# A change to a kernel

A Trainium2 kernel in raw Bass. Each change is traced through the code before it is run; then its result is given, and at the end why.

## The inputs

The reference program's inputs, by name, type and shape:

~~~text
x: float32 [3125, 256]
src: int32 [50000]
dst: int32 [50000]
edge_attr_64: float32 [50000, 64]
L0_gnn_W1: float32 [64, 256]
L0_gnn_b1: float32 [256]
L0_gnn_W2: float32 [256, 256]
L0_gnn_b2: float32 [256]
L0_gnn_U1: float32 [512, 256]
L0_gnn_c1: float32 [256]
L0_gnn_U2: float32 [256, 256]
L0_gnn_c2: float32 [256]
L0_mix_wq: float32 [256, 256]
L0_mix_wk: float32 [256, 256]
L0_mix_wv: float32 [256, 256]
L0_mix_wo: float32 [256, 256]
L0_mix_bo: float32 [256]
L0_mix_ln_k_g: float32 [64]
L0_mix_ln_k_b: float32 [64]
L0_mix_ln_v_g: float32 [64]
L0_mix_ln_v_b: float32 [64]
L0_ffn_gate_w: float32 [256, 16]
L0_ffn_gate_b: float32 [16]
L0_ffn_w1: float32 [16, 256, 512]
L0_ffn_w2: float32 [16, 256, 512]
L0_ffn_w3: float32 [16, 512, 256]
~~~

## The kernel

This version passes the check below. Parts that the changes do not touch are left out, as marked.

~~~python
import concourse.bass as bass
import concourse.mybir as mybir
from contextlib import ExitStack
f32 = mybir.dt.float32
f32r = mybir.dt.float32r
bf16 = mybir.dt.bfloat16
i32 = mybir.dt.int32
ALU = mybir.AluOpType
ACT = mybir.ActivationFunctionType
X = mybir.AxisListType.X
P = 128
N, D, E, RB = 3125, 256, 50000, 64
DC = D // P
NT = -(-N // P)
# ... lines 15 to 26 left out
NX, HF = 16, 512
HC = HF // P
SB = 256
CHUNKS = ((0, 6), (6, 12), (12, 16), (16, 20), (20, NT))
# ... lines 31 to 34 left out
TCUT = (0, 6, 12, 18, NT)
# ... lines 36 to 39 left out
KLAG = 9
KVCUT = (0, 6, 12, 18, 22, NT)
# ... lines 42 to 46 left out
NS = CAPB * SB // P
PARTS = ((0, 0), (0, 1), (1, 0))
EPS = 1e-5
MAGIC = 1597463007.0
# ... lines 51 to 72 left out
def gps_layer(nc, x_d, src_d, dst_d, first_d, rbf_d, W1_d, b1_d, W2_d, b2_d, U1_d, c1_d, U2_d, c2_d,
# ... lines 74 to 78 left out
    with ctx:
        def sb(name, shape, dt=f32):
            return ctx.enter_context(nc.sbuf_tensor(name, shape, dt))
        def sem(name):
            return ctx.enter_context(nc.semaphore(name))
        ident = sb("ident", [P, P])
        ones = sb("ones", [P, P])
        before = sb("before", [P, P])
# ... lines 87 to 110 left out
        rstd = sb("rstd", [P, NT])
        v_a = sb("v_a", [P, NT * 8])
        v_b = sb("v_b", [P, NT * 8])
        v_c = sb("v_c", [P, NT * 8])
        ssq = sb("ssq", [P, NT * 8])
        kvr = sb("kvr", [P, NT * 8])
        v_p = sb("v_p", [P, DC * 8])
        M = wkv[:, :, 0:D]
        big = sb("big", [P, NT * 2 * D])
        def part(mem, at, *shape):
            size = 1
            for n in shape:
                size *= n
            ap = mem[:, at:at + size]
            if len(shape) == 3:
                return ap.rearrange("p (a b c) -> p a b c", a=shape[0], b=shape[1])
            return ap if len(shape) == 1 else ap.rearrange("p (a b) -> p a b", a=shape[0])
        kvc = part(big, 0, NT, 2 * D)
        agg = part(big, 0, DC, AW)
        EV = DC * AW
        th = [part(big, EV + ET * D * i, ET, D) for i in range(2)]
        hgx = sb("hgx", [P, 2 * ET * D])
        r_v, r_u, r_w = (part(hgx, 1536 + 64 * i, 48) for i in range(3))
        xn = [sb(f"xn{i}", [P, D])[:, :] for i in range(2)] + [part(hgx, 512 + D * i, D) for i in range(2)]
        hg = [part(big, EV + ET * D * (2 + i), ET, D) for i in range(2)] + \
             [part(hgx, ET * D * i, ET, D) for i in range(2)]
        msg = [part(big, EV + ET * D * (4 + i), ET, D) for i in range(2)]
        fr = sb("fr", [P, 12 * 1024], f32r)
        h1s = [[part(fr, EG * DC * (2 * i + k), DC, EG) for k in range(2)] for i in range(2)]
        rbs = [part(fr, 4096 + EG * i, EG) for i in range(2)]
        W1s = [part(fr, 5120 + D * k, D) for k in range(2)]
        W2s = [part(fr, 5632 + DC * D * k, DC, D) for k in range(2)]
        U1s = [part(fr, 6656 + 1024 * k, 2 * DC, D) for k in range(2)]
        UMs = [part(fr, 8704 + 1024 * k, 2 * DC, D) for k in range(2)]
        xns = [[part(fr, 512 * (2 * i + k), DC, 2 * P) for k in range(2)] for i in range(2)]
        ags = [[part(fr, 2048 + 512 * (2 * i + k), DC, 2 * P) for k in range(2)] for i in range(2)]
        sts = [[part(fr, (4096, 10752)[i] + 512 * k, DC, 2 * P) for k in range(2)] for i in range(2)]
        ws = [[part(fr, 1024 * (2 * r + k), 4, D) for k in range(2)] for r in range(3)]
        xTs = [[part(fr, 6144 + 512 * (2 * i + k), DC, SB) for k in range(2)] for i in range(2)]
        hids = [[part(fr, 8192 + HC * SB * (2 * i + k), HC, SB) for k in range(2)] for i in range(2)]
        srcs = sb("srcs", [P, NG * ET], i32)
        dstf = sb("dstf", [P, NG * ET])
        rel = sb("rel", [P, NG * ET])
        dsti = rel[:, :].bitcast(i32)
# ... lines 155 to 160 stand in the diff
        below = rbf[0][:, 0:NG * ET]
        h1f = sb("h1f", [P, DC, EG])
        oh = [sb(f"oh{i}", [P, ET, FW]) for i in range(2)]
        idx = [sb(f"idx{i}", [P, ET], i32) for i in range(2)]
        sq = [h1f[:, i, :] for i in range(2)]
        oflat = [oh[i][:, :, :].rearrange("p s w -> p (s w)") for i in range(2)]
        xt2 = [oflat[i % 2][:, i // 2 * D:(i // 2 + 1) * D].rearrange("p (c q) -> p c q", c=DC) for i in range(4)]
        khs = [oflat[i][:, 0:2 * (P + 2)].rearrange("p (j c) -> p j c", j=2) for i in range(2)]
        vhs = [oflat[i][:, 2 * (P + 2):2 * (P + 2) + D] for i in range(2)]
        hflat = h1f[:, :, :].rearrange("p c e -> p (c e)")
        MX = EV + ET * D * 5
        kvt = part(big, MX, DC, P)
        kv_t = part(big, MX + 256, DC, P)
        kv_r = part(big, MX + 512, DC, P)
        A1 = part(big, MX + 512, DC, D)
        kv_s = v_b[:, 0:DC]
        sst = [part(hflat, 512 * i, DC, 2 * P) for i in range(2)]
        lg = part(big, EV, NT, NX)
        ohk = part(big, EV + 400, NT, 2, NX)
        t_b = part(big, EV + 1200, NT, 2, NX)
        me, cu = ([part(big, EV + 2000 + 448 * k + NX * (a + r), NX, b - a + 1)
                   for r, (a, b) in enumerate(zip(RCUT, RCUT[1:]))] for k in range(2))
        mask = [part(big, EV + 2896 + 112 * min(r, 1) * 1, NX, b - a + 1)
                for r, (a, b) in enumerate(((0, 6), (12, NT)))]
        t_a = part(big, EV + 3232, 8, NX)
        tcmp = part(big, EV + 3360, CAPB, NX)
        tops = part(big, EV + 4000, 2, NT)
        c_e = part(big, EV + 4064, NX)
        cend = part(big, EV + 4080, NX)
        off = part(big, EV + 4096, NX)
        texp_f = part(big, EV + 4112, CAPB)
        rank = part(big, EV + 4160, NT, 2).bitcast(i32)
        slo = part(big, EV + 4224, NT, 2).bitcast(i32)
        shi = part(big, EV + 4288, NT, 2).bitcast(i32)
        hsel = part(big, EV + 4352, NT, 2)
        hif = part(big, EV + 4416, NT, 2)
        nmr = part(big, EV + 4480, NT)
        marks = lambda mem, at, n: part(mem, at, n).bitcast(bf16)
        flat3 = lambda m: m[:, :, :].rearrange("p a b -> p (a b)")
        tB = [marks(mem, at, (b - a) * 2 * NS).rearrange("p (n v w) -> p n v w", v=2, w=NS)
              for (mem, at), a, b in zip(((flat3(U1), 0), (flat3(h1f), 0), (flat3(wkv), 0), (big, EV + 4608)),
                                         TCUT, TCUT[1:])]
        tE = [marks(mem, at, (b - a) * NS).rearrange("p (n w) -> p n w", w=NS)
              for (mem, at), a, b in zip(((rbf[0], 0), (rbf[1], 0), (big, EV + 5728), (oflat[1], 0)), TCUT, TCUT[1:])]
        c_i = sb("c_i", [P, NX], i32)
        texp = sb("texp", [P, CAPB], i32)
        lastp = sb("lastp", [P, 1], i32)
        wts = part(hgx, 64, NT, 2)
        exw = part(hgx, 128 + 3 * NS, NT)
        tab = part(hgx, 128, NS).bitcast(i32)
        dest = part(hgx, 128 + NS, NS).bitcast(i32)
        wslot = part(hgx, 128 + 2 * NS, NS)
        tf = [part(big, EV + 128 * i, NS) for i in range(2)]
        kth = part(big, EV + 256, NS, 2)
        w_own = part(hgx, 8, 2, 2)
        sloti = [part(big, EV + 448 + 96 * i, NS).bitcast(i32) for i in range(3)]
        upto = wq[:, 0, 0:P]
        wst = [[part(big, 1024 * (2 * r + i), 4, D) for i in range(2)] for r in range(3)]
        xfl = xnT[:, :, :].rearrange("p c n -> p (c n)")
        tA = [marks(xnT[:, k, :], 0, NT * P // 2).rearrange("p (t l) -> p t l", l=P) for k in range(2)]
        xs = [part(hgx, 512 + 2 * XW * i, 2, XW) for i in range(2)]
        gate = [part(xfl, 1024 + 512 * i, 512) for i in range(2)]
        hidf = [part(xfl, 2048 + 512 * i, 2, SB) for i in range(2)]
        ys = [part(xfl, 3072 + 512 * i, 2, D) for i in range(2)]
        ps = ctx.enter_context(nc.psum_tensor("ps", [P, 8, 512], f32))
        s_par = sem("params_in")
        s_wkv = sem("wkv_in")
        s_cen = sem("wkv_centred")
        s_x = [sem(f"x_in{i}") for i in range(len(XCUT))]
        s_cb = sem("node_biases_in")
        s_edge = sem("edge_tables_in")
        s_src = sem("src_in")
        s_const = sem("constants_made")
        s_pc = sem("pool_steps")
        s_xpad = sem("x_padding_zeroed")
        s_dve = sem("vector_steps")
        s_wsum = sem("wkv_heads_summed")
        s_left = sem("uncovered_marked")
        s_xn = sem("xn_made")
        s_xnst = [sem(f"xn_stored{i}") for i in range(XB)]
        s_tp = sem("xn_transposed")
        s_xt = sem("xt_copied")
        s_kv = sem("kv_projected")
# ... lines 244 to 249 stand in the diff
        s_mx = sem("mix_products")
        s_mv = sem("mix_vector")
        s_rbf = [sem(f"rbf_in{i}") for i in range(2)]
        s_whi = sem("edge_weights_high")
        s_wlow = sem("edge_weights_low")
        s_rhi = sem("rbf_high")
        s_rlo = sem("rbf_low")
        s_hhi = sem("edge_hidden_high")
        s_hlo = sem("edge_hidden_low")
        s_w1 = sem("edge_w1_done")
        s_silu = sem("edge_silu_done")
        s_w2 = sem("edge_w2_done")
        s_zb = sem("edge_bias_added")
        s_th = sem("edge_tanh_done")
        s_turn = sem("gather_turn")
        s_hg = [sem(f"src_rows_in{i}") for i in range(HB)]
        s_msg = sem("messages_made")
        s_sc = sem("messages_scattered")
        s_aggz = sem("aggregate_zeroed")
        s_agg = sem("window_added")
        s_cov = sem("uncovered_counted")
        s_flag = sem("flag_ready")
        s_gnn = sem("aggregate_done")
        s_xcb = sem("x_plus_biases")
        s_uhi = sem("update_weights_high")
        s_ulo = sem("update_weights_low")
        s_nhi = sem("node_operands_high")
        s_nlo = sem("node_operands_low")
        s_ux = sem("xn_parts_done")
        s_shi = sem("u1_silu_high")
        s_slo = sem("u1_silu_low")
        s_u1 = sem("u1_done")
        s_us = sem("u1_silu_done")
        s_uo = sem("u2_done")
        s_x1 = sem("x1_made")
        s_xn2 = sem("xn2_made")
        s_xn2st = [sem(f"xn2_stored{i}") for i in range(XN2B)]
        s_tp2 = sem("xn2_transposed")
        s_xt2 = sem("xt2_copied")
        s_lg = sem("logits_done")
        s_lgc = sem("logits_copied")
# ... lines 291 to 330 left out
        def _(sp):
            def row(ap, n, parts=P):
                return ap.rearrange("(a n) -> a n", a=1).to_broadcast([parts, n])
            for k, (a, b) in enumerate(zip(XCUT, XCUT[1:])):
# ... lines 335 to 338 left out
            sp.dma_start(basei[:, :], first_d.to_broadcast([P, NG])).then_inc(s_edge, 16)
# ... lines 340 to 375 left out
            for v in range(NB):
                for t in range(*XN2AT.get(v, (0, 0))):
                    store_xn2(t)
                for t0, end in CHUNKS:
                    if (end - 1) // 2 == v:
                        sp.wait_ge(s_x1, v + 3)
                        full = min(end, NT - 1)
                        sp.dma_start(out_d[t0 * P:full * P, :].rearrange("(t p) d -> p t d", p=P), x[:, t0:full, :])\
                            .then_inc(s_acc, 16)
                        if end == NT:
                            sp.dma_start(out_d[full * P:N, :], x[0:LAST, full, :]).then_inc(s_acc, 16)
            for t in range(*CHUNKS[-1]):
                store_xn2(t)
            sp.wait_ge(s_wt, 1)
            sp.dma_start(xn2_d[:, D:XW].rearrange("(t p) k -> p t k", p=P), wts).then_inc(s_wst, 16)
            sp.wait_ge(s_texp, 1)
            def load_w(i, p, first=False):
                e = sp.value_load(texp[0:1, ds(i, 1)], min_val=0, max_val=NX - 1)
                for r in range(3):
                    if not first:
                        sp.wait_ge(s_wlo[r], i - 1)
                    if r < 2:
                        for m, w_d in enumerate((w1_d, w2_d)):
                            sp.dma_start(wst[r][p][:, 2 * m:2 * m + 2, :],
                                         w_d[ds(e, 1), :, r * SB:(r + 1) * SB].rearrange("e (c p) h -> p (e c) h", p=P))\
                                .then_inc(s_win[r][p], 16)
                    else:
                        sp.dma_start(wst[r][p], w3_d[ds(e, 1), :, :].rearrange("e (c p) h -> p (e c) h", p=P))\
                            .then_inc(s_win[r][p], 16)
            load_w(0, 0, True)
            load_w(1, 1, True)
            sp.wait_ge(s_texp, 2)
            end = last_pair(sp, lastp)
            with sp.Fori(1, CAPB // 2) as j:
                with sp.If(end > j - 1):
                    load_w(j * 2, 0)
                    load_w(j * 2 + 1, 1)
            for p in range(2):
                sp.wait_ge(s_yst[p], 32 * end + 32)
            sp.sem_inc(s_out, 1)
            sp.wait_ge(s_out, 1)
        @block.gpsimd
        def _(pool):
            made = [0]
            def link(ins):
                made[0] += 1
                ins.then_inc(s_pc, 1)
                pool.wait_ge(s_pc, made[0])
            pool.memset(x[:, NT - 1, :], 0.0).then_inc(s_xpad, 1)
            link(pool.memset(ident[:, :], 0.0))
            link(pool.affine_select(out=ident[:, :], in_=ident[:, :], compare_op=ALU.not_equal, fill=1.0,
                                    base=0, pattern=[[-1, P]], channel_multiplier=1))
            link(pool.memset(ones[:, :], 1.0))
            link(pool.affine_select(out=before[:, :], in_=ones[:, :], compare_op=ALU.is_gt, fill=0.0,
# ... lines 430 to 435 stand in the diff
                           allow_small_or_imprecise_dtypes=True))
            link(pool.affine_select(out=valid[:, :], in_=ones[:, 0:1], compare_op=ALU.is_gt, fill=0.0,
                                    base=LAST, pattern=[[0, 1]], channel_multiplier=-1))
            for p in range(2):
                link(pool.memset(khs[p][:, :, P:P + 2], 1.0))
            link(pool.iota(spare[:, :], [[0, CAPB], [P, SB // P]], base=NP, channel_multiplier=1,
                           allow_small_or_imprecise_dtypes=True))
# ... lines 443 to 448 stand in the diff
            def scale_v(t):
                pool.wait_ge(s_kvr, t + 1)
                pool.wait_ge(s_khp, t + 1)
                pool.tensor_tensor(vhs[t % 2].rearrange("p (h d) -> p h d", d=HD),
                                   kvc[:, t, D:2 * D].rearrange("p (h d) -> p h d", d=HD),
                                   kvr[:, t * 8 + 4:t * 8 + 8].unsqueeze(2).to_broadcast([P, 4, HD]), ALU.mult)\
                    .then_inc(s_vh, 1)
            def centre_wkv():
                pool.wait_ge(s_wsum, 1)
                heads = wkv[:, :, :].rearrange("p c (h d) -> p (c h) d", d=HD)
                link(pool.tensor_scalar(v_p[:, :], v_p[:, :], 1.0 / HD, None, ALU.mult))
                pool.tensor_tensor(heads, heads, v_p[:, :].unsqueeze(2).to_broadcast([P, DC * 8, HD]), ALU.subtract)\
                    .then_inc(s_cen, 1)
            def edge_tables():
                pool.wait_ge(s_edge, 32)
                g = lambda ap: ap.rearrange("p (g s) -> p g s", s=ET)
                pool.tensor_copy(dstf[:, :], dsti)
                link(pool.tensor_copy(basef[:, :], basei[:, :]))
                link(pool.tensor_scalar(basef[:, :], basef[:, :], 0.0, float(AW - W), ALU.max, ALU.min))
                pool.tensor_copy(basei[:, :], basef[:, :])
                link(pool.tensor_tensor(g(rel[:, :]), g(dstf[:, :]),
                                        basef[:, :].unsqueeze(2).to_broadcast([P, NG, ET]), ALU.subtract))
                pool.tensor_scalar(cover, rel[:, :], 0.0, None, ALU.is_ge)
                link(pool.tensor_scalar(below, rel[:, :], float(W), None, ALU.is_lt))
                link(pool.tensor_tensor(cover, cover, below, ALU.mult))
            def edges_left():
                link(pool.tensor_scalar(dstf[:, :], dstf[:, :], 1.0, None, ALU.add))
                link(pool.tensor_tensor(cover, dstf[:, :], cover, ALU.mult))
                link(pool.tensor_tensor(dstf[:, :], dstf[:, :], cover, ALU.subtract))
                link(pool.tensor_scalar(dstf[:, :], dstf[:, :], -1.0, None, ALU.add))
                pool.tensor_scalar(cover, dstf[:, :], 0.0, None, ALU.is_ge)
                link(pool.tensor_scalar(below, dstf[:, :], float(N), None, ALU.is_lt))
                pool.tensor_tensor(cover, cover, below, ALU.mult).then_inc(s_left, 1)
            centre_wkv()
            pool.wait_ge(s_cb, 32)
            link(pool.tensor_tensor(cb[:, 0, :], cb[:, 0, :], cb[:, 1, :], ALU.add))
# ... lines 485 to 490 stand in the diff
                pool.wait_ge(s_xnst[p], 16 * ((NT + XB - 1 - p) // XB))
            pool.wait_ge(s_src, 16)
            def edges(n0):
                for i in range(NG):
                    pool.wait_ge(s_msg, n0 + max(i + 1, HB))
                    if type(n0) is not int:
                        pool.sem_inc(s_turn, 1)
                    for s in range(ET):
                        col = i * ET + s
                        pool.indirect_dma_start(hg[i % HB][:, s, :], None, xn_d[:, :],
                                                bass.IndirectOffsetOnAxis(srcs[:, col:col + 1], 0))\
                            .then_inc(s_hg[i % HB], 16)
            pool.wait_ge(s_kh, NT)
            pool.wait_ge(s_flag, 1)
            left = pool.value_load(flag[0:1, 0:1], min_val=0, max_val=E)
            edges(0)
            with pool.If(left > 0):
                with pool.Fori(0, NW) as w:
                    edges((w + 1) * NG)
            def node_low(v, q, n=2):
                for k, (halves, src) in enumerate(((xns[q], xnT), (ags[q], agg))):
                    pool.wait_ge(s_nhi, v * 2 + k + 1)
                    last = low([h[:, :, 0:n * P] for h in halves], src[:, :, ds(v * 2 * P, n * P)])
                last.then_inc(s_nlo, 1)
            def silu_low(v, q, n=2):
                pool.wait_ge(s_shi, v + 1)
                low([h[:, :, 0:n * P] for h in sts[q]], sst[q][:, :, 0:n * P]).then_inc(s_slo, 1)
            pool.sem_inc(s_slo, 2)
            for k in range(2):
                for q in range(2):
                    pool.wait_ge(s_nhi, 2 * k + q + 1)
                    low((xns, ags)[k][q], (xnT, agg)[k][:, :, q * 2 * P:(q + 1) * 2 * P])\
                        .then_inc((s_nxl, s_nlo)[k], 1)
            silu_low(0, 0)
            node_low(2, 0)
            with pool.Fori(0, NB // 2 - 2) as j:
                silu_low(j * 2 + 1, 1)
                node_low(j * 2 + 3, 1)
                silu_low(j * 2 + 2, 0)
                node_low(j * 2 + 4, 0)
            silu_low(NB - 4, 1)
            node_low(NB - 2, 1)
            silu_low(NB - 3, 0)
# ... lines 534 to 539 stand in the diff
            pool.wait_ge(s_tabi, 1)
            def gather_slots(i, p):
                pool.wait_ge(s_xsp, i + 1)
                pool.wait_ge(s_wsl, i + 1)
                if type(i) is int and i < 4:
                    at = tab[:, 2 * i:2 * i + 2]
                    pool.sem_inc(s_sidx, 1)
                else:
                    at = idx[p][:, 0:2]
                    pool.tensor_copy(at, tab[:, ds(i * 2, 2)]).then_inc(s_sidx, 1)
                    pool.wait_ge(s_tabi, 1)
                    pool.wait_ge(s_sidx, i + 1)
                for s in range(2):
                    pool.indirect_dma_start(xs[p][:, s, :], None, xn2_d[:, :],
                                            bass.IndirectOffsetOnAxis(at[:, s:s + 1], 0)).then_inc(s_xs[p], 16)
            def scatter_slots(i, jp, p):
                pool.wait_ge(s_tabi, 2)
                pool.tensor_copy(idx[p][:, 2:4], dest[:, ds(i * 2, 2)]).then_inc(s_didx, 1)
                pool.wait_ge(s_tabi, 2)
                pool.wait_ge(s_y, i + 3)
                if not (type(i) is int and i == 0):
                    pool.wait_ge(s_yst[1 - p], (jp + p) * 32)
                pool.wait_ge(s_didx, i + 3)
                pool.sem_inc(s_turn, 1)
                for s in range(2):
                    pool.indirect_dma_start(out_d[:, :], bass.IndirectOffsetOnAxis(idx[p][:, 2 + s:3 + s], 0),
                                            ys[p][:, s, :], None, bounds_check=N - 1, oob_is_err=False,
                                            compute_op=ALU.add).then_inc(s_yst[p], 16)
            pool.sem_inc(s_didx, 2)
            for i in range(4):
                gather_slots(i, i % 2)
            pool.wait_ge(s_texp, 2)
            end = last_pair(pool, lastp)
            pool.wait_ge(s_acc, 16 * (len(CHUNKS) + 1))
            gather_slots(4, 0)
            scatter_slots(0, 0, 0)
            gather_slots(5, 1)
            scatter_slots(1, 0, 1)
            with pool.Fori(3, CAPB // 2) as j:
                with pool.If(end > j - 1):
                    gather_slots(j * 2, 0)
                    scatter_slots(j * 2 - 4, j - 2, 0)
                    gather_slots(j * 2 + 1, 1)
                    scatter_slots(j * 2 - 3, j - 2, 1)
            for k in range(2):
                scatter_slots(end * 2 - 2 + 2 * k, end - 1 + k, 0)
                scatter_slots(end * 2 - 1 + 2 * k, end - 1 + k, 1)
        @block.scalar
        def _(act):
            def row(ap, n, parts=P):
                return ap.rearrange("(a n) -> a n", a=1).to_broadcast([parts, n])
# ... lines 591 to 603 left out
            def clear(u):
# ... lines 605 to 609 left out
                last = act.copy(big[:, a:b], before[:, 0:1].to_broadcast([P, b - a]))
# ... lines 611 to 614 left out
            for t in range(NT):
# ... lines 616 to 618 left out
                if t > KLAG:
                    clear(t - KLAG - 1)
# ... lines 621 to 698 left out
            def xn2(t):
                act.wait_ge(s_rs, next(k for k in range(len(CHUNKS)) if CHUNKS[k][1] > t) + 1)
# ... lines 701 to 703 left out
                act.activation(xn[t % XN2B], x[:, t, :], ACT.Identity, scale=rstd[:, t:t + 1], bias=nmr[:, t:t + 1])                    .then_inc(s_xn2, 1)
# ... lines 705 to 790 left out
                hid_high(i, p, 0)
                if last:
                    w3_high(i, j, p)
                    silu_g(i, 1)
                    hid_high(i, p, 1)
                    copy_y(i - 1, jn - 1, 1 - p)
                    return
                w_high(2, i, j, p, first=(type(i) is int and i == 0))
                if not (type(i) is int and i == 0):
                    copy_y(i - 1, jn - 1, 1 - p)
                silu_g(i, 1)
                hid_high(i, p, 1)
                if not last:
                    w_high(1, i + 1, jn, 1 - p)
            w_high(0, 0, 0, 0, True)
            slots_high(0, 0)
            w_high(1, 0, 0, 0, True)
            block_steps(0, 0, 0, 0)
            block_steps(1, 0, 1, 1)
            block_steps(2, 1, 0, 1)
            block_steps(3, 1, 1, 2)
            act.wait_ge(s_texp, 2)
            end = last_pair(act, lastp)
            with act.Fori(2, CAPB // 2 - 1) as j:
                with act.If(end > j):
                    block_steps(j * 2, j, 0, j)
                    block_steps(j * 2 + 1, j, 1, j + 1)
            block_steps(end * 2, end, 0, end)
            block_steps(end * 2 + 1, end, 1, end + 1, last=True)
            copy_y(end * 2 + 1, end, 1)
        @block.vector
        def _(dve):
            made = [0]
            def link(ins):
                made[0] = made[0] + 1
                ins.then_inc(s_dve, 1)
                dve.wait_ge(s_dve, made[0])
            def rsqrt(y, v, a, b):
                link(dve.tensor_scalar(a.bitcast(i32), v.bitcast(i32), 1, None, ALU.arith_shift_right))
                link(dve.tensor_scalar(y.bitcast(i32), a.bitcast(i32), -1.0, MAGIC, ALU.mult, ALU.add))
                for _ in range(3):
# ... lines 832 to 841 stand in the diff
            def moments(t):
                return dve.bn_aggr(mv[:, t, :], st6[:, t, :])
            def make_xn(t, nb, ready, stored, used):
                if t >= nb:
                    dve.wait_ge(stored[t % nb], t // nb * 16)
                    dve.wait_ge(used, t - nb + 3)
                dve.tensor_scalar(xn[t % nb], x[:, t, :], mv[:, t, 0:1], rstd[:, t:t + 1],
                                  ALU.subtract, ALU.mult).then_inc(ready, 1)
            def sum_sq(t, p):
                dve.wait_ge(s_kvd, t + 3)
                dve.tensor_reduce(ssq[:, t * 8:t * 8 + 8], sq[p].rearrange("p (h d) -> p h d", d=HD), X, ALU.add)\
                    .then_inc(s_sq, 1)
            def kv_batch(k):
                a, b = KVCUT[k], KVCUT[k + 1]
                return a, b, kvr[:, a * 8:b * 8], r_v[:, 0:(b - a) * 8], r_u[:, 0:(b - a) * 8], r_w[:, 0:(b - a) * 8]
            def kv_seed(k):
# ... lines 858 to 872 stand in the diff
                dve.tensor_tensor(khs[p][:, :, 0:P].rearrange("p j (h d) -> p j h d", d=HD),
                                  kvc[:, t, 0:D].rearrange("p (j h d) -> p j h d", j=2, d=HD),
                                  kvr[:, t * 8:t * 8 + 4].rearrange("p (j h) -> p j h", j=2).unsqueeze(3)
                                  .to_broadcast([P, 2, 2, HD]), ALU.mult).then_inc(s_kh, 1)
            def rbf_low(n0, i, p):
                dve.wait_ge(s_rhi, n0 + i + 1)
                q = slice(RB, P)
                dve.tensor_tensor(rbs[p][q, :], rbf[p][q, :], rbs[p][q, :].bitcast(f32), ALU.subtract)\
                    .then_inc(s_rlo, 1)
            def h1_low(n0, i, p):
                dve.wait_ge(s_hhi, n0 + i + 1)
                dve.tensor_tensor(h1s[p][1], h1f[:, :, :], h1s[p][0].bitcast(f32), ALU.subtract).then_inc(s_hlo, 1)
            dve.sem_inc(s_sq, 2)
            dve.sem_inc(s_rlo, 2)
            dve.sem_inc(s_hlo, 1)
            dve.sem_inc(s_zb, 4)
            dve.sem_inc(s_msg, HB)
            dve.sem_inc(s_agg, 2)
            dve.wait_ge(s_const, 1)
            def get_x(t):
                if t in XCUT:
                    dve.wait_ge(s_x[XCUT.index(t)], 16)
                return stats(t)
            for t in range(4):
                last = get_x(t)
            dve.wait_ge(s_wkv, 16)
            dve.tensor_reduce(v_p[:, :], wkv[:, :, :].rearrange("p c (h d) -> p (c h) d", d=HD), X, ALU.add)\
                .then_inc(s_wsum, 1)
            link(last)
            for t in range(4):
                last = moments(t)
            link(last)
            layer_stats(0, 4)
            for t in range(3):
                make_xn(t, XB, s_xn, s_xnst, s_tp)
            def weights_low():
                dve.wait_ge(s_whi, 2)
                dve.tensor_tensor(W1s[1], W1[:, :], W1s[0].bitcast(f32), ALU.subtract)
                dve.tensor_tensor(W2s[1], W2[:, :, :], W2s[0].bitcast(f32), ALU.subtract).then_inc(s_wlow, 1)
            def rows(a, b):
                for u in range(a, b):
                    last = get_x(u)
                link(last)
                for u in range(a, b):
                    last = moments(u)
                link(last)
            for t in range(NT + KLAG):
                if t + 3 < NT:
                    if t + 3 == 4:
                        layer_stats(4, 6)
                    if t + 3 == 10:
                        layer_stats(10, NT - 10)
                    make_xn(t + 3, XB, s_xn, s_xnst, s_tp)
                if t == 0:
                    rows(4, 10)
                if 2 <= t < NT + 2:
# ... lines 929 to 937 stand in the diff
                    rows(10 + 5 * (t - 1) // 2, 10 + 5 * t // 2)
                if t == 14:
                    dve.wait_ge(s_left, 1)
                    dve.tensor_reduce(left_p[:, :], cover, X, ALU.add).then_inc(s_cov, 1)
                if t == 19:
                    dve.wait_ge(s_cov, 2)
                    dve.tensor_copy(flag[:, :], ps[:, 7, 0:1]).then_inc(s_flag, 1)
                if t == NT + 3:
                    weights_low()
                if t == NT + 5:
                    rbf_low(0, 0, 0)
                    rbf_low(0, 1, 1)
            h1_low(0, 0, 0)
            def mix_kv():
                dve.wait_ge(s_kh, NT)
                dve.wait_ge(s_vh, NT)
                link(dve.memset(kvt, 0.0))
                dve.wait_ge(s_mx, 1)
                both = lambda ap: ap.unsqueeze(1).to_broadcast([P, DC, P])
                dve.tensor_copy(kv_s, ps[:, 4:6, P:P + 1].rearrange("p c n -> p (c n)"))
                dve.tensor_tensor(kv_t, ps[:, 4:6, 0:P], both(kgb[:, 0, :]), ALU.mult)
                link(dve.tensor_tensor(kv_r, ps[:, 6, 0:D].rearrange("p (c n) -> p c n", c=DC), both(kgb[:, 0, :]), ALU.mult))
                for c in range(DC):
                    dve.scalar_tensor_tensor(kv_t[:, c, :], kgb[:, 1, :], kv_s[:, c:c + 1], kv_t[:, c, :], ALU.mult, ALU.add)
                link(dve.scalar_tensor_tensor(kv_r, both(kgb[:, 1, :]), float(N), kv_r, ALU.mult, ALU.add))
                link(dve.tensor_scalar(kv_t, kv_t, vgb[:, 0:1], None, ALU.mult))
                for c in range(DC):
                    for h in range(2):
                        q = slice(h * HD, (h + 1) * HD)
                        last = dve.scalar_tensor_tensor(kvt[q, c, q], kv_r[q, c, q], vgb[q, 1:2], kv_t[q, c, q],
                                                        ALU.mult, ALU.add)
                link(last)
                dve.sem_inc(s_mv, 1)
            def mix_a1():
                dve.wait_ge(s_mx, 2)
                link(dve.tensor_copy(A1, ps[:, 4, :].rearrange("p (c n) -> p c n", c=DC)))
                dve.sem_inc(s_mv, 1)
            def mix_m():
                dve.wait_ge(s_mx, 3)
                link(dve.tensor_scalar(M, ps[:, 5, :].rearrange("p (c n) -> p c n", c=DC), 1.0 / N, None, ALU.mult))
                for c in range(DC):
# ... lines 979 to 989 left out
            def edges(n0, w0, w_n, base, rel_t, mix=(nothing, nothing, nothing)):
                def bias(i, p):
                    dve.wait_ge(s_w2, (n0 + i) * 2 + 6)
                    dve.tensor_tensor(th[p].rearrange("p (b s) d -> p b (s d)", b=2), ps[:, 2 + 4 * p:4 + 4 * p, :],
                                      b2bc[:, :, :].rearrange("p s d -> p (s d)").unsqueeze(1)
                                      .to_broadcast([P, 2, 2 * D]), ALU.add).then_inc(s_zb, 2)
                def onehot(i, p):
                    dve.wait_ge(s_sc, n0 + i + 1)
                    dve.tensor_tensor(oh[p][:, :, 0:w_n], iota[:, 0:w_n].unsqueeze(1).to_broadcast([P, ET, w_n]),
                                      rel_t[:, ds(i * ET, ET)].unsqueeze(2).to_broadcast([P, ET, w_n]), ALU.is_equal)
# ... lines 1000 to 1066 left out
            def top(a, b, k):
                q, n = slice(a, b), b - a
                shape = [P, n, NX]
                io = iota[:, 0:NX].unsqueeze(1).to_broadcast(shape)
                eq = t_a[:, 0:n, :]
                if k == 0:
                    dve.wait_ge(s_lgc, b + 2)
                    link(dve.tensor_tensor(lg[:, q, :], lg[:, q, :], gb[:, :].unsqueeze(1).to_broadcast(shape), ALU.add))
# ... lines 1075 to 1078 left out
                link(dve.tensor_tensor(eq, lg[:, q, :], m.unsqueeze(2).to_broadcast(shape), ALU.is_equal))
                link(dve.scalar_tensor_tensor(eq, eq, -float(NX), io, ALU.mult, ALU.add))
                link(dve.tensor_reduce(v_a[:, 0:n], eq, X, ALU.min))
                link(dve.tensor_tensor(ohk[:, q, k, :], eq, v_a[:, 0:n].unsqueeze(2).to_broadcast(shape), ALU.is_equal))
# ... lines 1083 to 1094 left out
                    link(dve.tensor_copy(me[r][:, :, 0], cu[r - 1][:, :, RCUT[r] - RCUT[r - 1]]))
                flat = lambda ap: ap.rearrange("p a b -> p (a b)")
                link(dve.tensor_tensor_scan(flat(cu[r]), flat(mask[r // 2]), flat(me[r]), 0.0, ALU.mult, ALU.add))
                dve.sem_inc(s_m12, 1)
            def picked(r):
                a, b = RCUT[r], RCUT[r + 1]
                n = b - a
                if r:
                    dve.wait_ge(s_cnt, r)
                of = ps[:, RBANK[r], D:D + NX * n].rearrange("p (e t) -> p t e", e=NX)
                link(dve.tensor_tensor(t_b[:, a:b, :, :], ohk[:, a:b, :, :],
                                       of.unsqueeze(2).to_broadcast([P, n, 2, NX]), ALU.mult))
                dve.sem_inc(s_rk, 1)
            def ranks(r):
                a, b = RCUT[r], RCUT[r + 1]
                link(dve.tensor_reduce(hsel[:, a:b, :], t_b[:, a:b, :, :], X, ALU.add))
                link(dve.tensor_copy(rank[:, a:b, :], hsel[:, a:b, :]))
                link(dve.tensor_scalar(slo[:, a:b, :], rank[:, a:b, :], P - 1, None, ALU.bitwise_and))
                link(dve.tensor_scalar(shi[:, a:b, :], rank[:, a:b, :], 7, None, ALU.arith_shift_right))
            def low_marks(c):
                a, b = TCUT[c], TCUT[c + 1]
                shape = [P, b - a, P]
                for k in range(2):
                    last = dve.tensor_tensor(tA[k][:, a:b, :], iota[:, 0:P].unsqueeze(1).to_broadcast(shape),
                                             slo[:, a:b, k].unsqueeze(2).to_broadcast(shape), ALU.is_equal)
                last.then_inc(s_lo, 1)
            dve.tensor_scalar(upto, before[:, :], -1.0, None, ALU.add)
            for m in mask:
                link(dve.memset(m, 1.0))
                link(dve.memset(m[:, :, 0], 0.0))
            for v in range(NB):
                n = min(2, NT - 2 * v)
                x1(v, v % 2, n)
                if v == 10:
                    picked(0)
                dve.wait_ge(s_x1, v + 3)
                for k in range(n):
                    last = stats(2 * v + k)
                link(last)
                for t0, end in CHUNKS:
                    if (end - 1) // 2 == v:
# ... lines 1136 to 1142 stand in the diff
                if v == 7:
                    top(0, 6, 0)
                if v == 8:
                    top(0, 6, 1)
                    count(0)
                if v == 9:
                    top(6, 12, 0)
                if v == 10:
                    ranks(0)
                    top(6, 12, 1)
                if v == 11:
                    count(1)
                    low_marks(0)
            top2(12, 20)
            picked(1)
            ranks(1)
            low_marks(1)
            top2(20, NT)
            count(2)
            link(dve.tensor_tensor(exw[:, :], tops[:, 1, :], tops[:, 0, :], ALU.subtract))
            dve.sem_inc(s_dif, 1)
            dve.wait_ge(s_ex, 1)
            link(dve.tensor_scalar(v_a[:, 0:NT], exw[:, :], 1.0, None, ALU.add))
            link(dve.reciprocal(wts[:, :, 0], v_a[:, 0:NT]))
            link(dve.tensor_tensor(wts[:, :, 1], wts[:, :, 0], exw[:, :], ALU.mult))
            dve.sem_inc(s_wt, 1)
            dve.wait_ge(s_cnt, 2)
            link(dve.tensor_scalar(c_i[:, :], ps[:, RBANK[2], D + 13 * NX:D + 14 * NX], float(SB - 1), None, ALU.add))
            link(dve.tensor_scalar(c_i[:, :], c_i[:, :], SB.bit_length() - 1, None, ALU.arith_shift_right))
            link(dve.tensor_copy(c_e, c_i[:, :]))
            link(dve.tensor_tensor_scan(cend, ones[:, 0:NX], c_e, 0.0, ALU.mult, ALU.add))
            link(dve.tensor_tensor(off, cend, c_e, ALU.subtract))
            def experts(a, b):
                shape = [P, b - a, NX]
                link(dve.tensor_tensor(tcmp[:, a:b, :], cend.unsqueeze(1).to_broadcast(shape),
                                       iota[:, a:b].unsqueeze(2).to_broadcast(shape), ALU.is_le))
                link(dve.tensor_reduce(texp_f[:, a:b], tcmp[:, a:b, :], X, ALU.add))
                link(dve.tensor_scalar(texp[:, a:b], texp_f[:, a:b], float(NX - 1), None, ALU.min))
                dve.sem_inc(s_texp, 1)
            def places(a, b):
                n = 2 * (b - a)
                each = lambda ap: ap[:, a:b, :, :].rearrange("p t k e -> p (t k) e")
                link(dve.tensor_tensor(each(t_b), each(ohk), off.unsqueeze(1).to_broadcast([P, n, NX]), ALU.mult))
# ... lines 1186 to 1188 left out
            def over(ap, c, shape):
                return ap[:, TCUT[c]:TCUT[c + 1], :].rearrange("p t k -> p (t k)").unsqueeze(2).to_broadcast(shape)
            def high_marks(c):
                shape = [P, 2 * (TCUT[c + 1] - TCUT[c]), NS]
                link(dve.tensor_tensor(tE[c], iota[:, 0:NS].unsqueeze(1).to_broadcast(shape), over(hif, c, shape),
                                       ALU.is_equal))
                dve.sem_inc(s_eq, 1)
                if c == NTC - 1:
                    dve.tensor_tensor(tB[c][:, :, 0, :], tE[c], over(tile_of, c, shape), ALU.mult).then_inc(s_hot, 1)
# ... lines 1198 to 1211 left out
            link(dve.tensor_scalar(lastp[:, :], lastp[:, :], 1, None, ALU.arith_shift_right))
# ... lines 1213 to 1217 left out
            link(dve.tensor_scalar(at, of, 1, None, ALU.arith_shift_right))
# ... lines 1219 to 1272 left out
            end = last_pair(dve, lastp)
            with dve.Fori(0, CAPB // 2 - 1) as j:
                with dve.If(end > j):
                    block_steps(j * 2, 0)
                    block_steps(j * 2 + 1, 1)
            block_steps(end * 2, 0)
            block_steps(end * 2 + 1, 1, last=True)
        @block.tensor
        def _(pe):
# ... lines 1282 to 1326 left out
            for t in range(NT):
# ... lines 1328 to 1332 left out
                if t >= KLAG:
                    sum_kv(t - KLAG, (t - KLAG) % 2, start=t == KLAG)
# ... lines 1335 to 1337 left out
            for t in range(NT - KLAG, NT):
# ... lines 1339 to 1555 left out
            end = last_pair(pe, lastp)
            with pe.Fori(0, CAPB // 2 - 1) as j:
                with pe.If(end > j):
# ... lines 1559 to 1566 left out
            expert_up(end * 2 + 1, 1, 0)
            expert_up(end * 2 + 1, 1, 1)
            expert_down(end * 2, 0)
            expert_down(end * 2 + 1, 1, r=0)
def kernel(x, src, dst, edge_attr_64, L0_gnn_W1, L0_gnn_b1, L0_gnn_W2, L0_gnn_b2, L0_gnn_U1, L0_gnn_c1,
# ... lines 1572 to 1597 left out
    args = [nc.dram_tensor(k, v.shape, mybir.dt.from_np(v.dtype), kind="ExternalInput").ap()
# ... lines 1599 to 1603 left out
~~~

## The check

Each version is built for the chip and then run in the instruction-level simulator with its race detector on. The run must end, and the outputs must be finite and agree with the reference within bounds. A version can fail by a data race, a semaphore race, a deadlock, NaN or inf, wrong values, a read of memory that it has not written, or a refusal by the build. The simulator fills memory that was never written with NaN and refuses most reads of bytes that still belong to an earlier tile. The race detector takes semaphore waits and drains, with what follows from them, as order. Queue order serves between TensorE's matmuls and transposes, except in the row-tile case below; on another engine it does not order a compute instruction's write after an earlier compute instruction's read, whatever the distance. It also counts as data races, when nothing orders them, two engines on one PSUM bank and 32-partition quadrant, reads included; two matmuls from different row tiles of one tiling mode into one bank and quadrant; and two Pool instructions in which different Q7 cores both read or both write the same 16 partitions, the cores being counted from each operand's start partition. A wait on an engine's compute instruction covers its earlier compute instructions. Most reads of SBUF or PSUM bytes last written under another tensor's name are refused, padding included.

## Change 1, to the kernel above

~~~diff
--- before.py
+++ after.py
@@ -155,6 +155,7 @@
         basef = sb("basef", [P, NG])
         basei = sb("basei", [P, NG], i32)
         left_p = sb("left_p", [P, 1])
+        minus_half = sb("minus_half", [P, 1])
         flag = sb("flag", [P, 1], i32)
         rbf = [sb(f"rbf{i}", [P, EG]) for i in range(2)]
         cover = rbf[1][:, 0:NG * ET]
@@ -244,6 +245,8 @@
         s_kvd = sem("kv_drained")
         s_sq = sem("squares_summed")
         s_kvr = sem("kv_rstd_made")
+        s_var = sem("variances_made")
+        s_root = sem("roots_guessed")
         s_kh = sem("k_scaled")
         s_vh = sem("v_scaled")
         s_khp = sem("kv_summed")
@@ -430,6 +433,7 @@
                                     base=0, pattern=[[1, P]], channel_multiplier=-1))
             link(pool.iota(iota[:, :], [[1, FW]], base=0, channel_multiplier=0,
                            allow_small_or_imprecise_dtypes=True))
+            pool.memset(minus_half[:, :], -0.5)
             link(pool.iota(tile_of[:, :, :], [[1, NT], [0, 2]], base=0, channel_multiplier=0,
                            allow_small_or_imprecise_dtypes=True))
             link(pool.iota(row_of[:, :], [[1, 2]], base=1, channel_multiplier=2,
@@ -443,6 +447,9 @@
             pool.sem_inc(s_const, 1)
             def low(halves, of):
                 return pool.tensor_tensor(halves[1], of, halves[0].bitcast(f32), ALU.subtract)
+            def guess(k, y, v):
+                pool.wait_ge(s_var, k + 1)
+                pool.tensor_tensor(y, v, minus_half[:, 0:1].to_broadcast(list(v.shape)), ALU.pow).then_inc(s_root, 1)
             def add_biases(t):
                 pool.wait_ge(s_xn, t + 1)
                 pool.tensor_tensor(x[:, t, :], x[:, t, :], cb[:, 0, :], ALU.add).then_inc(s_xcb, 1)
@@ -485,6 +492,10 @@
             edge_tables()
             edges_left()
             for t in range(NT):
+                if t in KVCUT:
+                    k = KVCUT.index(t)
+                    n = (KVCUT[k + 1] - t) * 8
+                    guess(k, kvr[:, t * 8:t * 8 + n], r_v[:, 0:n])
                 scale_v(t)
                 add_biases(t)
             for p in range(XB):
@@ -534,6 +545,7 @@
             node_low(NB - 1, 0, 1)
             silu_low(NB - 2, 1)
             silu_low(NB - 1, 0, 1)
+            guess(len(KVCUT) - 1, rstd[:, CHUNKS[-1][0]:NT], v_c[:, 0:NT - CHUNKS[-1][0]])
             for p in range(XN2B):
                 pool.wait_ge(s_xn2st[p], 16 * ((NT + XN2B - 1 - p) // XN2B))
             pool.wait_ge(s_wst, 16)
@@ -832,10 +844,18 @@
                     link(dve.tensor_tensor(a, y, y, ALU.mult))
                     link(dve.scalar_tensor_tensor(b, a, -0.5, v, ALU.mult, ALU.mult))
                     link(dve.scalar_tensor_tensor(y, b, 1.5, y, ALU.add, ALU.mult))
-            def layer_stats(t, n):
+            def layer_stats(t, n, last=False):
                 q = slice(t, t + n)
                 v = v_c[:, 0:n]
                 link(dve.tensor_scalar(v, mv[:, q, 1], EPS, None, ALU.add))
+                if last:
+                    y, a, b = rstd[:, q], v_a[:, 0:n], v_b[:, 0:n]
+                    dve.sem_inc(s_var, 1)
+                    dve.wait_ge(s_root, len(KVCUT))
+                    link(dve.tensor_tensor(a, y, y, ALU.mult))
+                    link(dve.scalar_tensor_tensor(b, a, -0.5, v, ALU.mult, ALU.mult))
+                    link(dve.scalar_tensor_tensor(y, b, 1.5, y, ALU.add, ALU.mult))
+                    return
                 rsqrt(rstd[:, q], v, v_a[:, 0:n], v_b[:, 0:n])
             def stats(t):
                 return dve.bn_stats(st6[:, t, :], x[:, t, :])
@@ -858,15 +878,14 @@
                 a, b, y, v, u, w = kv_batch(k)
                 dve.wait_ge(s_sq, b + 2)
                 link(dve.tensor_scalar(v, ssq[:, a * 8:b * 8], EPS, None, ALU.add))
-                link(dve.tensor_scalar(u.bitcast(i32), v.bitcast(i32), 1, None, ALU.arith_shift_right))
-                link(dve.tensor_scalar(y.bitcast(i32), u.bitcast(i32), -1.0, MAGIC, ALU.mult, ALU.add))
-            def kv_step(k, i):
+                dve.sem_inc(s_var, 1)
+            def kv_step(k):
                 a, b, y, v, u, w = kv_batch(k)
+                dve.wait_ge(s_root, k + 1)
                 link(dve.tensor_tensor(u, y, y, ALU.mult))
                 link(dve.scalar_tensor_tensor(w, u, -0.5, v, ALU.mult, ALU.mult))
                 link(dve.scalar_tensor_tensor(y, w, 1.5, y, ALU.add, ALU.mult))
-                if i == 2:
-                    dve.sem_inc(s_kvr, b - a)
+                dve.sem_inc(s_kvr, b - a)
             def scale_k(t, p):
                 dve.wait_ge(s_kvr, t + 1)
                 dve.wait_ge(s_khp, t + 1)
@@ -929,9 +948,8 @@
                     sum_sq(t - 2, t % 2)
                 if t >= 5 and t - 1 in KVCUT:
                     kv_seed(KVCUT.index(t - 1) - 1)
-                for i in range(3):
-                    if t - 1 - i in KVCUT[1:]:
-                        kv_step(KVCUT.index(t - 1 - i) - 1, i)
+                if t - 2 in KVCUT[1:]:
+                    kv_step(KVCUT.index(t - 2) - 1)
                 if t >= KLAG:
                     scale_k(t - KLAG, (t - KLAG) % 2)
                 if 1 <= t < 7:
@@ -1136,7 +1154,7 @@
                         for t in range(t0, end):
                             last = moments(t)
                         link(last)
-                        layer_stats(t0, end - t0)
+                        layer_stats(t0, end - t0, end == NT)
                         link(dve.scalar_tensor_tensor(nmr[:, t0:end], mv[:, t0:end, 0], -1.0, rstd[:, t0:end],
                                                       ALU.mult, ALU.mult))
                         dve.sem_inc(s_rs, 1)
~~~

### Trace

1. Hunks in order.
 - New SBUF tensor `minus_half` [P,1], 4 bytes per partition.
 - New semaphores `s_var` and `s_root`.
 - Pool: unlinked `pool.memset(minus_half[:, :], -0.5)` between two linked iotas.
 - Pool: new `guess(k, y, v)`, which waits on `s_var`, does a `tensor_tensor` with `ALU.pow`, and increments `s_root`.
 - Pool tile loop: `guess` at each t in KVCUT, before `scale_v(t)`.
 - Pool: a sixth `guess` after the last `silu_low`, on `rstd` and `v_c`.
 - Vector: `layer_stats` gains a `last` branch on `v_c`, `v_a`, `v_b`, `rstd`.
 - Vector: `kv_seed` writes only `r_v` and increments `s_var`. `kv_step(k)` waits on `s_root`, does one Newton step, and increments `s_kvr` by b-a.
 - Vector loop: one step at `t - 2 in KVCUT[1:]` replaces three at lags 1, 2, 3.
 - The last chunk calls `layer_stats` with `end == NT`.

2. Is `minus_half` written before it is read? The memset carries no increment, but the next instruction is `link(pool.iota(tile_of...))`, whose `s_pc` wait covers earlier Pool instructions. The first `guess` comes much later on the same engine. Closed by that link. The operands of `guess` (`kvr`, `r_v`, `rstd`, `v_c`, `minus_half`) are all SBUF, so Pool's lack of a PSUM port is not touched. Whether the build takes `ALU.pow` in a Pool `tensor_tensor` is not something the Trainium skill says.

3. Constants. N = 3125 gives NT = 25. KVCUT = (0, 6, 12, 18, 22, 25) gives batches of 6, 6, 6, 4, 3 tiles. The widest `r_v` use is 48 columns, the size of the part. KLAG = 9, so the vector loop runs t = 0..33.
 - Seeds, `t >= 5 and t - 1 in KVCUT`: t = 7, 13, 19, 23, 26 for k = 0..4.
 - Steps, `t - 2 in KVCUT[1:]`: t = 8, 14, 20, 24, 27.

4. Is `r_v` overwritten while Pool still reads it? Seed 1 at t = 13 comes after step 0 at t = 8, which waited `s_root >= 1`, that is, for the end of guess 0. Every later pair has the same form. The Newton reads of `r_v` are followed by `link`s. No race here.

5. Do the `s_var` counts match? Five seeds give 1..5, and the last `layer_stats` gives 6. `guess(len(KVCUT) - 1, ...)` is guess(5) and waits for 6. `s_root` reaches 6 and the vector side waits `len(KVCUT)` = 6. Each is incremented by one engine only. In `kv_seed` and `layer_stats` the `sem_inc(s_var, 1)` follows a `link`, so the written value has landed. Counts agree.

6. Does `s_kvr` arrive early enough for `scale_k`? At t = 9, `scale_k(0)` needs 1 and step 0 gave 6. At t = 15 tile 6 needs 7 and has 12. At t = 27 tile 18 needs 19 and has 22 from step 3. At t = 31 tile 22 needs 23 and has 25. Provided each step is passed, these waits are met.

7. Can each step be passed? This is a new wait of Vector on Pool, and Pool reaches `guess(k)` only after every `scale_v` and `add_biases` of earlier tiles. The Pool waits are `pool.wait_ge(s_kvr, t + 1)`, `pool.wait_ge(s_khp, t + 1)` and `pool.wait_ge(s_xn, t + 1)`. The `s_khp` increments and the body of `sum_kv` are left out, so what `s_khp >= t + 1` must mean needs deriving.

8. `scale_v(t)` writes `vhs[t % 2]`, which `sum_kv(t - 2)` reads. Its only waits are `s_kvr` and `s_khp`. `s_kvr` comes from the vector steps, which in the passing version cover whole batches without regard to `sum_kv`. So only `s_khp >= t + 1` can guard the double buffer, and it must imply that `sum_kv(t - 2)` is done. That fits an initial 2 plus one per tile. A larger initial value would let Pool overwrite operands still being read. `sum_kv(t)` in turn consumes `khs[t % 2]`, produced by `scale_k(t)`, which runs only in the vector loop at iteration t + 9.

9. First trip, k = 0. Pool reaches guess(0) after `centre_wkv`, the bias wait, `edge_tables` and `edges_left`. The printed waits there are `s_wsum` (posted before the vector loop), `s_cb` and `s_edge` (DMAs). The issue of the `s_cb` loads is left out. Nothing printed needs vector t = 8 or later.

10. k = 1, step at vector t = 14. Pool must pass `scale_v(5)`, needing `s_khp >= 6`, so `sum_kv(3)`, so `scale_k(3)` at vector t = 12. 12 < 14, so it passes. `add_biases(5)` needs `s_xn >= 6`, long met.

11. k = 2, step at vector t = 20. Pool must pass `scale_v(11)`: `s_khp >= 12`, `sum_kv(9)`, `scale_k(9)` at vector t = 18. 18 < 20, so it passes. The tensor engine does `sum_kv(9)` in its iteration 18; `xn` 18 was made at vector t = 15.

12. k = 3, step at vector t = 24 (24 - 2 = 22, index 4, minus 1 = 3). It waits `s_root >= 4`, which needs `guess(3)`, issued by Pool at its t = 18. Before that stands `scale_v(17)`, which needs `s_khp >= 18`, hence `sum_kv(15)`, hence `scale_k(15)`. That one is issued at vector iteration 15 + 9 = 24. Inside iteration 24 the order is:
 `if t - 2 in KVCUT[1:]: kv_step(...)`
 then `if t >= KLAG: scale_k(t - KLAG, ...)`.
 So `scale_k(15)` stands behind the wait in `kv_step(3)`. At that wait the vector engine has done `scale_k(0..14)`, `sum_kv` can be done up to 14, and `s_khp` is at most 2 + 15 = 17.

13. Could another path release Pool? `s_root` is incremented only in `guess`, and Pool's program is sequential: waits for guess(3) sit behind `scale_v(17)`. `s_kvr` is already 18 after step 2, so only `s_khp` blocks. The loop is Vector (`s_root` 4) → Pool (`s_khp` 18) → Tensor (`scale_k(15)`) → Vector. No DMA or ScalarE event enters it. The old `kv_step` had no wait on Pool, so it had no such edge. The cycle does not depend on timing.

14. Remaining places. Step 4 at t = 27 needs `scale_v(21)`, `sum_kv(19)`, `scale_k(19)` at t = 28: the same cycle again. In the last `layer_stats`, Pool's sixth guess follows `silu_low(NB - 1, 0, 1)`. The last chunk's stats come after x1 of the last pair, which already depends on that low half through the second update product; no reverse wait is printed. Numerically, pow(-0.5) followed by one Newton step is at least as good as a magic-number seed with three, if pow is accurate.

15. Weighing. The cycle at vector t = 24 is certain on every schedule and comes before any output. The only earlier risk is a refusal of `pow` on Pool, for which nothing printed speaks. The forecast is a hang: Vector waits for `s_root` 4, Pool for `s_khp` 18, and Tensor for `scale_k(15)`.

Verdict before the run: it deadlocks (chance of passing: 4 in 100).

### Result

The version deadlocked.

~~~text
DeadlockException: Deadlock detected!
simulate(): machine quiescent with 11 timeline(s) still parked — deadlock:
  Core 0: DVE waits for PL, PL waits for PE, PE waits for DVE.
  The program has branches, so an instruction said to be still to come may never run.
  Core 0: DVE is stuck at I-6817 (TensorTensor, kernel.py:885): roots_guessed (Sem130) is 3 and must be >= 4. PL I-580 (TensorTensor, kernel.py:452) would add 1, but comes 2 instructions after I-576, where PL is stuck; 2 more instructions would add to it.
  Core 0: PL is stuck at I-576 (TensorTensor, kernel.py:459): kv_summed (Sem133) is 17 and must be >= 18. PE I-10965 (Matmult, kernel.py:1327) would add 1, but comes 3 instructions after I-10962, where PE is stuck; 9 more instructions would add to it.
  Core 0: PE is stuck at I-10962 (EventSemaphore, just before kernel.py:1326): k_scaled (Sem131) is 15 and must be >= 16. DVE I-6826 (TensorTensor, kernel.py:892) would add 1, but comes 5 instructions after I-6817, where DVE is stuck; 9 more instructions would
~~~

## Trying a fix

Step 12 found this: DVE's `roots_guessed` at 3 below 4, PL's `kv_summed` at 17 below 18 and PE's `k_scaled` at 15 below 16 are its three waits. Step 14's repeat at t = 27 needs the same repair: each `guess` must stand earlier in Pool's order.

~~~diff
--- before.py
+++ after.py
@@ -493,8 +493,8 @@
             edges_left()
             for t in range(NT):
-                if t in KVCUT:
-                    k = KVCUT.index(t)
-                    n = (KVCUT[k + 1] - t) * 8
-                    guess(k, kvr[:, t * 8:t * 8 + n], r_v[:, 0:n])
+                if t + 6 in KVCUT:
+                    k = KVCUT.index(t + 6) - 1
+                    a, b = KVCUT[k], KVCUT[k + 1]
+                    guess(k, kvr[:, a * 8:b * 8], r_v[:, 0:(b - a) * 8])
                 scale_v(t)
                 add_biases(t)
~~~

The guesses now stand before `scale_v` of tiles 0, 6, 12, 16 and 19. The last two need `scale_k(13)` and `scale_k(16)`, at vector iterations 22 and 25, ahead of the steps at 24 and 27. Pool now waits earlier for seeds 3 and 4, at iterations 23 and 26; these need only older scaled tiles. Left-out waits and the sixth guess, never yet reached, are the remaining risks. Chance of passing: 88 in 100.

The patched version passed the check.

The run confirms that all six guesses are reached and that the check passes; the patched version was not run on a chip. The patch cures the cycle and keeps the move to Pool. Its cost is that `scale_v(16)` and `scale_v(17)` now stand behind the wait for seed 3, and `scale_v(19)` to `scale_v(21)` behind the wait for seed 4, each with its `add_biases`. The try's "each `guess` must stand earlier" is too wide: guesses 0, 1 and 2 keep tiles 0, 6 and 12, and only guesses 3 and 4 move, from 18 and 22 to 16 and 19. Its forecast about those seeds rested partly on left-out lines.

## Why change 1 failed

The rule is that a wait must not sit ahead of work that its own increment depends on. It comes from the code and the message. Before the change `kv_seed` and `kv_step` kept the seed on Vector, with no wait on Pool. The hang page of the Trainium skill lists unsatisfiable semaphore waits as a cause of hangs, so a chip would hang too (not run).

The trace in hindsight. The verdict of a deadlock was right. Step 12 decided it, with step 13 closing the other ways out. Step 6 has a wrong count: at t = 27 `kv_step(4)` stands ahead of `scale_k(18)`, so `s_kvr` would be 25 there and not 22; the wait for 19 is met either way. Step 8 inferred the initial 2 of `s_khp`, which is set in left-out lines; the reported count, with fifteen tiles scaled, agrees with 2 + 15. The doubt in step 2 about `ALU.pow` is settled only for this build and simulator, not for the chip. The second cycle of step 14, at Vector t = 27, was never reached; the patched version lacks it, since `guess(4)` then follows `scale_v(18)`, which needs `scale_k(16)` from iteration 25. Step 14's words on the last chunk rested partly on left-out lines, and the passing run agrees with them.

To carry over. When a computation moves to another in-order engine and the first engine waits for it, trace what stands ahead of it in the new queue, for each batch, and check that none of it needs work the first engine issues after that wait; early batches may pass while a later, shorter one closes the cycle.
